# A change to a kernel

A Trainium2 kernel in Tile. Each change is traced through the code before it is run; then its result is given, and at the end why.

## The inputs

From the reference program:

~~~python
kernel_name = 'mk_adj_seq_d1_adj_256_870abe'
def setup_inputs(seed: int = 0):
    np.random.seed(seed)
    _w = jnp.asarray
    def _rec_inputs():
        import jax
        import jax.numpy as jnp
        _gk = jax.random.key(seed)
        x = -9.806e-05 + 1 * jax.random.normal(jax.random.fold_in(_gk, 1), (16, 1024, 256), jnp.float32)
        _a = jax.random.bernoulli(jax.random.fold_in(_gk, 2), 0.00390625, (1024, 1024))
        _a = jnp.logical_or(_a, jnp.swapaxes(_a, -1, -2))
        _a = jnp.logical_or(_a, jnp.eye(1024, dtype=bool))
        _af = _a.astype(jnp.float32)
        _af = _af * jax.random.uniform(jax.random.fold_in(_gk, 3), (1024, 1024), jnp.float32, 0.05, 0.189921)
        adj = _af
        return x, adj
    x, adj = _rec_inputs()
    def _L0_gnn_setup():
        import jax, jax.numpy as jnp
        import numpy as np
        B, C, D = (16, 128, 256)
        key = jax.random.key(seed)
        ks = jax.random.split(key, 12)
        s = 0.05
        return {'h_t': jax.random.normal(ks[0], (B, C, D), jnp.float32), 'A_a': jax.random.normal(ks[1], (C, C), jnp.float32) * s, 'A_m': jax.random.normal(ks[2], (C, C), jnp.float32) * s, 'W1': jax.random.normal(ks[3], (2 * D, D), jnp.float32) * s, 'b1': jax.random.normal(ks[4], (D,), jnp.float32) * s, 'W2': jax.random.normal(ks[5], (D, 1), jnp.float32) * s, 'b2': jax.random.normal(ks[6], (1,), jnp.float32) * s, 'Wa': jax.random.normal(ks[7], (D, D), jnp.float32) * s, 'ba': jax.random.normal(ks[8], (D,), jnp.float32) * s, 'Wm': jax.random.normal(ks[9], (D, D), jnp.float32) * s, 'bm': jax.random.normal(ks[10], (D,), jnp.float32) * s, 'beta1': jnp.float32(1.0), 'beta2': jnp.float32(1.0), 'beta3': jnp.float32(1.0)}
    _L0_gnn_all = _L0_gnn_setup()
    _L0_gnn_in = {k: v for k, v in _L0_gnn_all.items() if k in ('W1', 'b1', 'W2', 'b2', 'Wa', 'ba', 'Wm', 'bm', 'beta1', 'beta2', 'beta3', )}
    del _L0_gnn_all
    return {
        "x": x,
        "adj": adj,
        "L0_gnn_W1": _L0_gnn_in["W1"],
        "L0_gnn_b1": _L0_gnn_in["b1"],
        "L0_gnn_W2": _L0_gnn_in["W2"],
        "L0_gnn_b2": _L0_gnn_in["b2"],
        "L0_gnn_Wa": _L0_gnn_in["Wa"],
        "L0_gnn_ba": _L0_gnn_in["ba"],
        "L0_gnn_Wm": _L0_gnn_in["Wm"],
        "L0_gnn_bm": _L0_gnn_in["bm"],
        "L0_gnn_beta1": _L0_gnn_in["beta1"],
        "L0_gnn_beta2": _L0_gnn_in["beta2"],
        "L0_gnn_beta3": _L0_gnn_in["beta3"],
    }
~~~

## The kernel

This version passes the check below. Parts that the changes do not touch are left out, as marked.

~~~python
from contextlib import ExitStack
import concourse.bass as bass
import concourse.tile as tile
from concourse import bass_isa, mybir
from concourse._compat import with_exitstack
FP = mybir.dt.float32
FR = mybir.dt.float32r
I32 = mybir.dt.int32
AF = mybir.ActivationFunctionType
ALU = mybir.AluOpType
AX = mybir.AxisListType
P = 128
@with_exitstack
def kernel_body(
    ctx: ExitStack,
    tc: tile.TileContext,
    x: bass.AP,
    xT: bass.AP,
    adj: bass.AP,
    adjT: bass.AP,
    W1: bass.AP,
    b1: bass.AP,
# ... lines 23 to 32 left out
):
    nc = tc.nc
    B, N, D = x.shape
    NT = N // P
    DC = D // P
    GB = 4
    NG = B // GB
    GD = GB * D
    W = 64
    NW = P // W
    TW = 5
    E = TW * P
    S = 24
    U = W // 2
    V = 16
    FROM = [0, 11, 24, 37, 48]
    NEW = [0] + [v + V for v in FROM[:-1]]
    RC = 5 + S
    BIG = float(N * N)
    assert D == 256 and DC == 2 and NW == 2 and S % 8 == 0 and FROM[-1] + V == W and len(FROM) == TW
    const = ctx.enter_context(tc.tile_pool(name="const", bufs=1))
    dram = ctx.enter_context(tc.tile_pool(name="dram", bufs=1, space=bass.MemoryType.DRAM))
    table = [dram.tile([N, 2 * GD], FP, name=f"table{g}") for g in range(NG)]
    adj_flat = adjT.rearrange("v (u one) -> (v u) one", one=1)
    x_rows = x.rearrange("b n d -> n b d")
    xT_rows = xT.rearrange("b (c p) n -> p (b c) n", p=P)
    def load_rows(src, n, name, engine=nc.scalar, at_=None):
        t = const.tile([P, n], FP, name=name) if at_ is None else at_
        engine.dma_start(t, bass.AP(tensor=src.tensor, offset=src.offset, ap=[[0, P], [1, n]]))
        return t
    def load_weights(src, name, engine=nc.scalar):
        t = const.tile([P, DC, D], FP, name=name)
        engine.dma_start(t, src.rearrange("(c p) k -> p c k", p=P))
        return t
    w_u = load_weights(W1[0:D], "w_u")
    def fixed(shape, name, dt=FP):
        return const.tile(shape, dt, name=name)
    ones = fixed([P, 2], "ones")
    nc.vector.memset(ones[:, 0:1], 1.0)
    nc.vector.memset(ones[:, 1:2], -1.0)
    nc.scalar.activation(fixed([P, 2], "gated"), ones, AF.Sigmoid)
    ukey = fixed([P, N], "ukey")
    nc.vector.tensor_tensor_scan(ukey, ones[:, 0:1].to_broadcast([P, N]), ones[:, 1:2].to_broadcast([P, N]),
                                 float(N + 1), ALU.mult, ALU.add)
    upto = fixed([P, E], "upto")
    nc.vector.tensor_scalar(upto, ukey[:, :E], -1.0, float(N), ALU.mult, ALU.add)
    rows32 = fixed([P, 32], "rows32")
    nc.vector.transpose(rows32, upto[:, :32])
    row = rows32[:, 0:1]
    for q in range(1, P // 32):
        sl = slice(32 * q, 32 * q + 32)
        nc.vector.tensor_scalar(row[sl], row[sl], float(32 * q), None, ALU.add)
    late = fixed([P, 1], "late")
    nc.vector.tensor_scalar(late, row, float(W), None, ALU.is_ge)
    soon = fixed([P, 1], "soon")
    nc.vector.tensor_scalar(soon, row, float(W), None, ALU.is_lt)
    inw = fixed([P, 1], "inw")
    nc.vector.scalar_tensor_tensor(inw, late, -float(W), row, ALU.mult, ALU.add)
    bounds = fixed([P, 2, TW], "bounds")
    for j in range(TW):
        nc.gpsimd.memset(bounds[:, 0, j:j + 1], float(NEW[j]))
        nc.gpsimd.memset(bounds[:, 1, j:j + 1], float(FROM[j]))
    reached = fixed([P, TW], "reached")
    nc.vector.tensor_scalar(reached, bounds[:, 0, :], inw, None, ALU.is_le)
    start_ = fixed([P, TW], "start_")
    nc.vector.tensor_scalar(start_, upto[:, :TW], float(P), BIG, ALU.mult, ALU.add)
    nc.vector.tensor_tensor(start_, start_, reached, ALU.mult)
    nc.vector.tensor_scalar(start_, start_, -BIG, None, ALU.add)
    until = fixed([P, 1], "until")
    nc.vector.tensor_scalar(bounds[:, 1, :], bounds[:, 1, :], inw, None, ALU.is_le, ALU.add, accum_out=until)
    nc.vector.tensor_scalar(until, until, float(P), None, ALU.mult)
    place = fixed([P, TW, V], "place")
    for j in range(TW):
        nc.gpsimd.tensor_copy(place[:, j, :], upto[:, FROM[j]:FROM[j] + V])
    ident = fixed([P, P], "ident")
    nc.vector.tensor_scalar(ident, upto[:, :P], row, None, ALU.is_equal)
    slot, nth = fixed([P, E], "slot"), upto[:, :S]
    for j in range(TW):
        for half in range(2):
            nc.gpsimd.tensor_copy(
                slot[:, j * P + half * W:j * P + half * W + W].rearrange("p (e f g) -> p e f g", e=2, f=8),
                upto[:, j * P:(j + 1) * P].rearrange("p (e g half f) -> p half e f g", e=2, g=4, half=2)[:, half ^ j % 2])
    spot = fixed([P, 2], "spot")
    before = fixed([P, P], "before")
    for j in range(2):
        nc.vector.scalar_tensor_tensor(before, slot[:, j * P:(j + 1) * P], float(-j * P), ident, ALU.add, ALU.mult,
                                       accum_out=spot[:, j:j + 1])
    nc.vector.tensor_scalar(before, upto[:, :P], row, None, ALU.is_gt)
    nc.vector.tensor_scalar(before[:, W:], before[:, W:], late, None, ALU.mult)
    slot_of = fixed([P, NW, TW], "slot_of")
    for j in range(2):
        nc.vector.tensor_scalar(slot_of[:, 0, j::2], upto[:, j:TW:2], float(P), spot[:, j:j + 1], ALU.mult, ALU.add)
    nc.vector.tensor_copy(slot_of[:, 1, :], slot_of[:, 0, :])
    unit = fixed([P, P], "unit", FR)
    nc.vector.tensor_scalar(unit, upto[:, :P], 0.0, None, ALU.is_ge)
    edge = fixed([P, 1], "edge")
    nc.vector.tensor_scalar(edge, inw, 0.0, None, ALU.is_equal)
    def spread(parts, v):
        nc.vector.tensor_copy(parts, v)
        nc.vector.tensor_tensor(parts[W:], v[W:], parts[W:].bitcast(FP), ALU.subtract)
        nc.vector.tensor_scalar(parts, parts.bitcast(FP), edge, None, ALU.mult)
    b1_p = fixed([P, D], "b1_p", FR)
    bias_p = fixed([P, D], "bias_p", FR)
    uidx = const.tile([P, NT * NW, TW], I32, name="uidx")
    vidx = const.tile([P, NT * NW, TW], I32, name="vidx")
    val = const.tile([P, NT * NW, TW], FP, name="val")
    onehot = const.tile([P, NT * NW, TW, V], mybir.dt.bfloat16, name="onehot")
    whose = const.tile([P, NT * NW, E], mybir.dt.uint8, name="whose")
    thr = const.tile([P, NT], FP, name="thr")
    rest = const.tile([P, NT], FP, name="rest")
    nc.gpsimd.memset(val, 0.0)
    turns = const.tile([P, NT + 1], I32, name="turns")
    main = ctx.enter_context(ExitStack())
    gat = main.enter_context(tc.tile_pool(name="gat", bufs=1))
    one = main.enter_context(tc.tile_pool(name="one", bufs=1))
    big = main.enter_context(tc.tile_pool(name="big", bufs=2))
    hts = main.enter_context(tc.tile_pool(name="hts", bufs=1))
    wk = main.enter_context(tc.tile_pool(name="wk", bufs=3))
    lst = ExitStack()
    lists_done = lst.close
    lst = lst.enter_context(tc.tile_pool(name="lst", bufs=1))
    psc = main.enter_context(tc.tile_pool(name="psc", bufs=2, space=bass.MemoryType.PSUM))
    psa = main.enter_context(tc.tile_pool(name="psa", bufs=1, space=bass.MemoryType.PSUM))
    psm = main.enter_context(tc.tile_pool(name="psm", bufs=3, space=bass.MemoryType.PSUM))
    def small(name):
        return psm.tile([P, 512], FP, name="misc")
    def aside(vt):
        return psc.tile([P, GD], FP, name="pc") if vt < EARLY - 1 else small("pl")
    NF = 8
    at_slot, free = {}, list(range(NF))
    EARLY = 4
    fetched = []
    for i in range(NF):
        fetched.append(gat.tile([P, 2 * GD], FP, name=f"fetched{i}"))
    for unset in (fetched[NF - 3][:, :GD], fetched[NF - 2], fetched[NF - 1][:, GD:]):
        nc.gpsimd.memset(unset, 0.0)
    def lists(vt):
        key = fetched[vt + 1][:, :N] if vt < EARLY else lst.tile([P, N], FP, name="key", bufs=1)
        (nc.sync if vt < EARLY else nc.gpsimd).dma_start(key, adjT[vt * P:(vt + 1) * P, :])
        yield "load"
        R = lst.tile([P, RC], FP, name="R", bufs=4)
        top = R[:, 5:5 + S]
        count = lst.tile([P, 1], FP, name="count", bufs=4)
        unread = whose[:, vt * NW:(vt + 1) * NW, :].rearrange("p w e -> p (w e)")[:, :N]
        for c in range(0, N, N if vt < EARLY else N // 2):
            c = slice(c, c + (N if vt < EARLY else N // 2))
            nc.vector.scalar_tensor_tensor(key[:, c], key[:, c], 0.0, ukey[:, c], ALU.not_equal, ALU.mult)
            yield "op"
        yield "slot"
        nc.scalar.activation(unread, key, AF.Sign, accum_out=count)
        yield "cut"
        cand = lst.tile([P, N // P, 8], FP, name="cand", bufs=2)
        for c in range(N // P):
            nc.vector.max(cand[:, c, :], key[:, c * P:(c + 1) * P])
            if c < N // P - 1:
                yield "op"
        yield "cut"
        cut = lst.tile([P, 1], FP, name="cut", bufs=2)
        nc.vector.tensor_reduce(cut, cand[:, :, 7], AX.X, ALU.max)
        yield "op"
        keys = cand.rearrange("p c e -> p (c e)")
        nc.vector.scalar_tensor_tensor(keys, keys, cut, keys, ALU.is_ge, ALU.mult)
        yield "op"
        for s in range(0, S, 8):
            nc.vector.max(top[:, s:s + 8], keys)
            yield "op"
            if s + 8 < S:
                nc.vector.scalar_tensor_tensor(keys, keys, top[:, s + 7:s + 8], keys, ALU.is_lt, ALU.mult)
                yield "op"
        used = lst.tile([P, S], FP, name="used", bufs=4)
        nc.vector.tensor_scalar(used, top, 0.0, None, ALU.is_gt, ALU.add, accum_out=R[:, 0:1])
        yield "op"
        nc.vector.tensor_scalar(R[:, 2:3], row, float(N), float(vt * P * N), ALU.mult, ALU.add)
        yield "op"
        nc.vector.memset(R[:, 3:4], 1.0)
        yield "op"
        nc.vector.tensor_copy(R[:, 4:5], inw)
        yield "op"
        ahead_ = lst.tile([P, TW], FP, name="ahead", bufs=4)
        nc.vector.tensor_scalar(ahead_, reached, R[:, 0:1], None, ALU.mult)
        yield "step"
        pw = aside(vt)
        nc.tensor.matmul(pw[:, :TW], before, ahead_, start=True, stop=True)
        yield "wait"
        first = R[:, 1:2]
        from_ = lst.tile([P, TW], FP, name="from", bufs=4)
        nc.vector.tensor_tensor(from_, pw[:, :TW], start_, ALU.add)
        yield "op"
        nc.vector.tensor_reduce(first, from_, AX.X, ALU.max)
        yield "op"
        held = lst.tile([P, 1], FP, name="held", bufs=4)
        nc.vector.tensor_scalar(held, first, -1.0, until, ALU.mult, ALU.add)
        yield "op"
        nc.vector.tensor_scalar(held, held, 0.0, R[:, 0:1], ALU.max, ALU.min)
        yield "op"
        nc.vector.tensor_tensor(R[:, 0:1], held, first, ALU.add)
        yield "op"
        nc.vector.tensor_tensor(rest[:, vt:vt + 1], count, held, ALU.subtract)
        yield "cut"
        mark = lst.tile([P, E], FP, name="made", bufs=1)
        nc.vector.tensor_scalar(mark, slot, R[:, 0:1], None, ALU.is_lt)
        yield "op"
        none = lst.tile([P, 1], FP, name="none", bufs=4)
        nc.vector.tensor_scalar(none, held, 0.0, float(N + 1), ALU.is_equal, ALU.mult)
        yield "op"
        nc.vector.tensor_scalar(held, held, -1.0, None, ALU.add)
        yield "op"
        nc.vector.scalar_tensor_tensor(mark, slot, first, mark, ALU.is_ge, ALU.mult)
        yield "op"
        last = lst.tile([P, 1], FP, name="last", bufs=4)
        nc.vector.scalar_tensor_tensor(used, nth, held, top, ALU.is_equal, ALU.mult, accum_out=last)
        yield "op"
        nc.vector.tensor_tensor(thr[:, vt:vt + 1], last, none, ALU.add)
        yield "op"
        RR = lst.tile([P, NW, RC], FP, name="RR", bufs=2)
        few = lst.tile([P, E], mybir.dt.uint8, name="few", bufs=2)
        yield "slot"
        for w, mine in enumerate((soon, late)):
            nc.vector.tensor_scalar(RR[:, w, :], R, mine, None, ALU.mult)
        yield "step"
        nc.gpsimd.tensor_copy(few, mark)
        for w in range(NW):
            for h in range(2):
                nc.gpsimd.dma_start(whose[h * W:(h + 1) * W, vt * NW + w, :], few[w * W:(w + 1) * W])
        pe = aside(vt)
        for j in range(TW):
            nc.tensor.matmul(pe[:, j * NW * RC:(j + 1) * NW * RC], mark[:, j * P:(j + 1) * P],
                             RR.rearrange("p w r -> p (w r)"), start=True, stop=True)
        M = NW * TW
        L = lst.tile([P, M, RC], FP, name="L", bufs=2)
        nc.scalar.copy(L.rearrange("p (w j) r -> p w j r", w=NW),
                       pe[:, :M * RC].rearrange("p (j w r) -> p w j r", w=NW, r=RC))
        yield "wait"
        s_of = lst.tile([P, M], FP, name="s_of", bufs=2)
        nc.vector.tensor_tensor(s_of, slot_of.rearrange("p w j -> p (w j)"), L[:, :, 1], ALU.subtract)
        yield "op"
        eq = lst.tile([P, M, S], FP, name="eq", bufs=1)
        nc.vector.tensor_tensor(eq, nth.unsqueeze(1).to_broadcast([P, M, S]),
                                s_of.unsqueeze(2).to_broadcast([P, M, S]), ALU.is_equal)
        yield "op"
        nc.vector.tensor_tensor(eq, eq, L[:, :, 5:], ALU.mult)
        yield "op"
        k_of = lst.tile([P, M], FP, name="k_of", bufs=2)
        nc.vector.tensor_reduce(k_of, eq, AX.X, ALU.add)
        yield "op"
        sl = slice(vt * NW, (vt + 1) * NW)
        nc.vector.tensor_scalar(uidx[:, sl].rearrange("p w j -> p (w j)"), k_of, -1.0, float(N), ALU.mult, ALU.add)
        yield "op"
        nc.vector.tensor_tensor(k_of, L[:, :, 2], k_of, ALU.subtract)
        yield "op"
        nc.vector.scalar_tensor_tensor(k_of, L[:, :, 3], -BIG, k_of, ALU.mult, ALU.add)
        yield "op"
        nc.vector.tensor_scalar(vidx[:, sl].rearrange("p w j -> p (w j)"), k_of, BIG + N, None, ALU.add)
        yield "op"
        wanted.extend((i, j) for i in range(vt * NW, (vt + 1) * NW) for j in range(TW))
        yield "cut"
        col = L.rearrange("p (w j) r -> p w j r", w=NW)
        nc.vector.tensor_tensor(
            onehot[:, sl], place.unsqueeze(1).to_broadcast([P, NW, TW, V]),
            col[:, :, :, 4:5].to_broadcast([P, NW, TW, V]), ALU.is_equal)
    wanted = []
    def fetch_val(n):
        for i, j in wanted[:n]:
            nc.gpsimd.indirect_dma_start(
                out=val[:, i, j:j + 1], out_offset=None, in_=adj_flat,
                in_offset=bass.IndirectOffsetOnAxis(ap=vidx[:, i, j:j + 1], axis=0),
                bounds_check=N * N - 1, oob_is_err=False)
        del wanted[:n]
    longest = const.tile([P, NT], FP, name="longest")
    def count_rest():
        most = const.tile([P, 1], FP, name="most")
        nc.vector.tensor_reduce(most, longest, AX.X, ALU.max)
        nc.vector.tensor_copy(turns[:, :NT], longest)
        nc.vector.tensor_copy(turns[:, NT:], most)
    due = {}
    def after(step, f):
        due.setdefault(step, []).append(f)
    FIRST = 6
    order = [(g, vt) for some in (range(FIRST), range(FIRST, NT)) for g in range(2) for vt in some]
    again = [(g, vt) for g in range(2) for vt in range(FIRST, NT)]
    order += [(g, vt) for g in range(2, NG) for vt in range(NT)]
    hTs = {}
    NH = NT + 2
    def hT_places(pool, n, first=0):
        return [pool.tile([P, GB, DC, P], FP, name=f"hT{first + i}") for i in range(n)]
    hT_free = hT_places(hts, NH)
    def drop_hT(k, step=None):
        t = hTs.pop(k)
        if step is None:
            hT_free.append(t)
        else:
            after(step, lambda: hT_free.append(t))
    def load_hT(k, engine=nc.sync):
        g, nt = k
        hTs[k] = hT_free.pop(0)
        engine.dma_start(hTs[k].rearrange("p b c n -> p (b c) n"),
                         xT_rows[:, g * GB * DC:(g + 1) * GB * DC, nt * P:(nt + 1) * P])
    def load_halves(k, step):
        g, nt = k
        t = hTs[k] = hT_free.pop(0)
        for i in range(2):
            sl = slice(i * W, (i + 1) * W)
            after(step + i, lambda sl=sl: nc.gpsimd.dma_start(
                t[sl].rearrange("p b c n -> p (b c) n"),
                xT_rows[sl, g * GB * DC:(g + 1) * GB * DC, nt * P:(nt + 1) * P]))
    def copy_h(k, engine=nc.scalar):
        g, nt = k
        engine.dma_start(table[g][nt * P:(nt + 1) * P, GD:].rearrange("n (b d) -> n b d", b=GB),
                            x_rows[nt * P:(nt + 1) * P, g * GB:(g + 1) * GB, :])
    def half_product(p, hT, wt, h, begun):
        for bb in range(2):
            for i in range(DC):
                nc.tensor.matmul(p[:, bb * D:(bb + 1) * D], hT[:, 2 * h + bb, i, :], wt[:, i, :],
                                 start=(i == 0 and not begun), stop=(i == DC - 1), skip_group_check=begun)
    def add_row(p, parts):
        nc.tensor.matmul(p, unit, parts.unsqueeze(1).to_broadcast([P, 2, D]),
                         start=True, stop=False, skip_group_check=True)
    behind = []
    def copied(step, t, p):
        if step >= ROOM and step % T in BEHIND:
            behind.append((t, p))
        else:
            nc.scalar.copy(t, p)
    def rows(k, tab=None):
        g, nt = k
        for h in range(2):
            step = yield
            c = slice(2 * h * D, (2 * h + 2) * D)
            p = small("p")
            half_product(p, hTs[k], w_u, h, False)
            t = big.tile([P, 2 * D], FP, name=f"tab{h}") if tab is None else tab[:, c]
            copied(step, t, p)
# ... lines 365 to 371 left out
    def halves(k):
        X = cuts[k] = [big.tile([P, GD], FR, name="X", bufs=3)]
        if k >= APART:
            for h in range(2):
                step = yield
                c = slice(2 * h * D, (2 * h + 2) * D)
                p = small("p")
                add_row(p, b1_p)
                half_product(p, hTs[order[k]], w_v, h, True)
                nc.scalar.copy(X[0][:, c], p)
                step = yield
                nc.tensor.matmul(p, minus[0], X[0][:, c], start=False, stop=True, skip_group_check=True)
                if h == 0:
                    X.append(big.tile([P, GD], FR, name="X", bufs=3))
                copied(step, X[1][W:, c], X[0][W:, c].bitcast(FP))
                for w in range(NW):
                    copied(step, X[w][(1 - w) * W:(2 - w) * W, c], p[w * W:(w + 1) * W])
            return
        low = one.tile([P, GD], FP, name="low")
        for h in range(2):
            step = yield
            c = slice(2 * h * D, (2 * h + 2) * D)
            p = small("p")
            add_row(p, b1_p)
            half_product(p, hTs[order[k]], w_v, h, True)
            nc.scalar.copy(X[0][:, c], p)
            nc.scalar.copy(low[:, c], p)
        after(step + (2 if k else 1), lambda: nc.vector.tensor_tensor(low, low, X[0].bitcast(FP), ALU.subtract))
        step = yield
        X.append(big.tile([P, GD], FR, name="X", bufs=3))
        copied(step, X[1][W:], X[0][W:].bitcast(FP))
        for w in range(NW):
            step = yield
            copied(step, X[w][(1 - w) * W:(2 - w) * W], low[w * W:(w + 1) * W])
# ... lines 406 to 408 left out
    def do(step):
        for f in due.pop(step, ()):
            f()
    def go(gen, step):
        try:
            gen.send(step)
        except StopIteration:
            pass
    T = TW * NW
    BS = NG * NT
    EVS = 3
    ROOM, MORE, LISTS, AHEAD = 10, 3, 110, 14
    BEHIND = (5, 6, 7, 8)
    APART, minus = 24, []
    def where(n):
        k, s = divmod(n, T)
        w, j = divmod(s, TW)
        return k, *order[k], w, j
    def fetch(n):
        k, g, vt, w, j = where(n)
        at_slot[n] = free.pop(0)
        nc.gpsimd.indirect_dma_start(
            out=fetched[at_slot[n]], out_offset=None, in_=table[g],
            in_offset=bass.IndirectOffsetOnAxis(ap=uidx[:, vt * NW + w, j:j + 1], axis=0),
            bounds_check=N - 1, oob_is_err=False)
    def whole(pieces):
        return (said for said in pieces if said not in ("op", "slot"))
    made = [whole(lists(vt)) if vt < EARLY else lists(vt) for vt in range(NT)]
    turn = [(g, vt) for g in range(2) for vt in (*range(FIRST, NT), *range(FIRST))]
    tabs = [fetched[0][:, :GD], fetched[NF - 1][:, :GD], *(f[:, GD:] for f in fetched)]
    for i in range(NT):
        load_hT(turn[i])
        if i in (0, 1, 3, 5):
# ... lines 442 to 448 left out
    COPIES = 2
# ... lines 450 to 454 left out
    def load_mark(q):
        marks[q] = big.tile([P, E], FR, name="mark")
        nc.scalar.copy(marks[q], whose[:, order[q // NW][1] * NW + q % NW, :])
    def warm(times):
        acc = psa.tile([P, 2, D], FP, name="acc")
        for i in range(times):
            nc.tensor.matmul(acc, unit, b1_p.unsqueeze(1).to_broadcast([P, 2, D]), start=True, stop=True)
    m = 0
    piece = None
# ... lines 464 to 502 left out
    def scale_late():
        nc.vector.tensor_scalar(ba_b, ba_b, be2, None, ALU.mult)
        nc.vector.scalar_tensor_tensor(bias, bias, be3, ba_b, ALU.mult, ALU.add)
        spread(bias_p, bias)
        nc.vector.tensor_scalar(ba_c, ba_c, be2, None, ALU.mult)
        nc.vector.scalar_tensor_tensor(bias_c, bias_c, be3, ba_c, ALU.mult, ALU.add)
        nc.scalar.activation(w_a, w_a, AF.Copy, scale=be2)
        nc.scalar.activation(w_m, w_m, AF.Copy, scale=be3)
        hT_free.append(spare_)
    def expand(n):
        k, g, vt, w, j = where(n)
        pcs[n] = psc.tile([P, GD], FP, name="pc")
        for h in range(2):
            c = slice(2 * h * D, (2 * h + 2) * D)
            nc.tensor.matmul(pcs[n][:, c], marks[n // TW][:, j * P:(j + 1) * P], cuts[k][w][:, c],
                             start=True, stop=True)
    def left_adj(n):
        k, g, vt, w, j = where(n)
        i = vt * NW + w
        lefts[n] = wk.tile([P, 2 * GB - 1, V], FP, name="left", bufs=5)
        nc.scalar.activation(lefts[n][:, 1::GB, :],
                             onehot[:, vt * NW + w, j, :].unsqueeze(1).to_broadcast([P, GB // 2, V]),
                             AF.Copy, scale=val[:, vt * NW + w, j:j + 1])
    running = []
    def piece_of(r, n):
        said = next(r[0], None)
        if said is None:
            running.remove(r)
        else:
            r[1:] = said not in ("slot", "step"), n + {"load": 8, "wait": 2, "slot": 1, "step": 1}.get(said, 0)
    def fill(n, gap=True):
        for r in running:
            if r[1] == gap and r[2] <= n:
                piece_of(r, n)
                break
    def add(n):
        t = fetched[at_slot[n]][:, :GD]
        nc.vector.tensor_tensor(t, t, pcs.pop(n), ALU.add)
    def gate(n):
        t = fetched[at_slot[n]][:, :GD].rearrange("p (b d) -> p b d", b=GB)
        sc = wk.tile([P, GB], FP, name="sc")
# ... lines 544 to 547 left out
        gt = wk.tile([P, GB], FP, name="gt")
        nc.scalar.activation(gt, sc, AF.Sigmoid, bias=b2_b)
# ... lines 550 to 554 left out
    def aggregate(n):
        left, f = lefts.pop(n), fetched[at_slot[n]]
        i, r = divmod(n, 2)
        if r == 0:
            accs[i] = psa.tile([P, 2, D], FP, name="acc")
        for b in range(GB):
            nc.tensor.matmul(accs[i][b * 2 * V:(b + 1) * 2 * V, r, :],
                             left[:, 2 * b - b % 2:2 * b - b % 2 + 2].rearrange("p k v -> p (k v)"),
                             f[:, GD + b * D:GD + (b + 1) * D], start=(r == 0), stop=True, skip_group_check=True)
    def pair_end(i):
        evs[i] = one.tile([P, 2, D], FP, name=f"ev{i % EVS}")
        nc.scalar.copy(evs[i], accs.pop(i))
    def turn_over(k, w, q, step):
        if w == 0 and q == 0:
            LTs[k] = one.tile([P, GB, 2, DC, P], FP, name="LT")
        LT = LTs[k]
        apart = k == BS - 1 and w == NW - 1
        n = k * T + w * TW
        def turn(c, of, v0, v1):
            pt = small("pt").rearrange("p (k v) -> p k v", v=W)
            for j in of:
                i, r = divmod(n + j, 2)
                nc.tensor.matmul(pt[:, :, FROM[j]:FROM[j] + V], evs[i][:, r, c * P:(c + 1) * P], ident,
                                 is_transpose=True, start=(j == of[0]), stop=True, skip_group_check=True)
            copied(step, LT[:, :, :, c, w * W + v0:w * W + v1].rearrange("p b k v -> p (b k) v"), pt[:, :, v0:v1])
# ... lines 580 to 589 left out
        def times_h():
            m = LT.rearrange("p (b two) k c n -> p b (two k c) n", two=2)[:, :, DC:3 * DC, v]
            h = hTs[order[k]].rearrange("p (b two) c n -> p b (two c) n", two=2)[:, :, :, v]
            nc.vector.tensor_tensor(m, m, h, ALU.mult)
            if apart and q == 1:
                drop_hT(order[k])
        after(step + (1 if k == BS - 1 or w else 2), times_h)
    def block_end(k):
        g, vt = order[k]
# ... lines 599 to 602 left out
        for h in range(2):
# ... lines 604 to 616 left out
            o = big.tile([P, 2, D], FP, name="z", bufs=4)
# ... lines 618 to 624 left out
    def tail_rows(t, v, m, f):
        g, vt = order[BS - 1]
        for i in range(P // m):
            b = g * GB + i + (f * P // m if m == W else 0)
            yield hbs[BS - 1][i * m:(i + 1) * m, f, :], t[b, vt * P + v:vt * P + v + m, :]
    def tail(parts, step):
# ... lines 631 to 634 left out
        n = len(parts) * D
        nc.tensor.matmul(pz[:, :n], unit, bias_p.unsqueeze(1).to_broadcast([P, len(parts), D]),
                         start=True, stop=False, skip_group_check=True)
        for i, wt in enumerate((w_m, w_a)):
            for r in range(len(parts)):
                for d in range(DC):
                    for b in range(c):
                        bb = r * c + b
                        nc.tensor.matmul(pz[b * m:(b + 1) * m, r * D:(r + 1) * D], LT[:, bb, i if bb % 2 else 1 - i, d, v:v + m],
                                         wt[:, d, :], start=False, stop=(i == 1 and d == DC - 1), skip_group_check=True)
            if i == 0:
                step = yield
        def add():
            z = hb[:, f:f + len(parts), :]
            nc.vector.scalar_tensor_tensor(z, z, be1, pz[:, :n].rearrange("p (r d) -> p r d", d=D), ALU.mult, ALU.add)
            for part in parts:
                for i, (z, o) in enumerate(tail_rows(out, *part)):
                    (nc.scalar if i % 2 else nc.sync).dma_start(o, z)
        after(step + 1, add)
    advance = {0: (3,), 2: (3,), 4: (3,)}
    start_list = dict(zip((7, 14, 44, 82), range(EARLY, NT)))
    at, pending = {}, []
    def plan(blocks, ns):
        for k, pieces in zip(blocks, ns):
            pending.append((pieces[0], k))
            at.update((n, k) for n in pieces)
    plan(turn[NT:], ((2, 4), (8, 9), (10, 15), (19, 20), (25, 29), (30, 35), (39, 40), (45, 47)))
    for g, first in ((2, 60), (3, 140)):
        plan([(g, vt) for vt in range(NT)], ((first + 9 + 10 * i, first + 14 + 10 * i) for i in range(NT)))
    pending.extend((order.index(k) * T - T + 1, k) for k in again)
    pending.sort()
    begun = set(turn[:NT])
    end = ending = parts = piece = last = None
    def made_rows(n):
        nonlocal piece, last
        while pending and (pending[0][1] in hTs or hT_free and pending[0][0] - AHEAD <= n):
            k = pending.pop(0)[1]
# ... lines 672 to 676 left out
        if n in at:
            if at[n] != last:
                last = at[n]
                piece = rows(last)
                next(piece)
            go(piece, n)
# ... lines 683 to 722 left out
    def refill():
        nonlocal ahead
        while free and ahead < total:
            fetch(ahead)
            ahead += 1
    def gather_in(n):
        aggregate(n)
        free.append(at_slot.pop(n))
        refill()
        fetch_val(1 + (n % 3 == 0))
        if n % 2:
            ends.append(n // 2)
    def pair_ends():
        while ends:
            pair_end(ends.pop(0))
    done, ends = 0, []
    def gather_to(last_in):
        nonlocal done
        while done < min(last_in, total):
            gather_in(done)
            done += 1
    for n in range(total + 2):
# ... lines 745 to 752 left out
        if n >= ROOM:
            fill(n, False)
        if n < total - 3:
            products(n, k, s)
# ... lines 757 to 767 left out
        if n == 1:
            bias = load_rows(bm, D, "bias", nc.sync, spare[:, 1])
            ba_b = load_rows(ba, D, "ba_b", nc.sync, spare[:, 2])
            bias_c, ba_c = fixed([P, DC], "bias_c"), fixed([P, DC], "ba_c")
            nc.sync.dma_start(bias_c, bm.rearrange("(c p) -> p c", p=P))
            nc.sync.dma_start(ba_c, ba.rearrange("(c p) -> p c", p=P))
# ... lines 774 to 784 left out
        if n in start_list:
            running.append([made[start_list[n]], True, n])
            piece_of(running[-1], n)
        if n < ROOM:
            fill(n, False)
        if n == LISTS:
            assert not running and all(next(x, None) is None for x in made)
            lists_done()
            more = main.enter_context(tc.tile_pool(name="more", bufs=1))
            hT_free.extend(hT_places(more, MORE, NH))
            minus.append(more.tile([P, P], FR, name="minus"))
            nc.vector.tensor_scalar(minus[0], ident, -1.0, None, ALU.mult)
        if n == 120:
            nc.gpsimd.partition_all_reduce(longest, rest, P, bass_isa.ReduceOp.max)
            after(n + 12, count_rest)
    do(total + 2)
    assert not due and not hTs and all(next(x, None) is None for x in made)
    main.close()
    any_left = nc.values_load(turns[0:1, NT:NT + 1], min_val=0, max_val=N,
                              skip_runtime_bounds_check_because="a count of at most N")
    with tc.If(any_left > 0):
        with ExitStack() as s2:
            fb = s2.enter_context(tc.tile_pool(name="fb", bufs=1))
            fw = s2.enter_context(tc.tile_pool(name="fw", bufs=2))
            b1_f = load_rows(b1, D, "fb_b1", nc.sync, fb.tile([P, D], FP, name="fb_b1"))
            fps = s2.enter_context(tc.tile_pool(name="fps", bufs=1, space=bass.MemoryType.PSUM))
            for vt in range(NT):
                hb = fb.tile([P, B, D], FP, name="fb_h")
                nc.sync.dma_start(hb, x_rows[vt * P:(vt + 1) * P, :, :])
                pvb = fb.tile([P, B, D], FP, name="fb_pv")
                for b in range(B):
                    hT = fw.tile([P, DC, P], FP, name="fb_hT")
                    nc.sync.dma_start(hT, xT_rows[:, b * DC:(b + 1) * DC, vt * P:(vt + 1) * P])
                    pp = fps.tile([P, D], FP, name="fb_pp")
                    for c in range(DC):
                        nc.tensor.matmul(pp, hT[:, c, :], w_v[:, c, :], start=(c == 0), stop=(c == DC - 1))
                    nc.vector.tensor_tensor(pvb[:, b, :], pp, b1_f, ALU.add)
                adj_b = fb.tile([P, N], FP, name="fb_adj")
                nc.sync.dma_start(adj_b, adjT[vt * P:(vt + 1) * P, :])
                key = fb.tile([P, N], FP, name="fb_key")
                nc.vector.scalar_tensor_tensor(key, adj_b, 0.0, ukey, ALU.not_equal, ALU.mult)
                nc.vector.scalar_tensor_tensor(key, key, thr[:, vt:vt + 1], key, ALU.is_lt, ALU.mult)
                am = fb.tile([P, 2, B, D], FP, name="fb_am")
                nc.vector.memset(am, 0.0)
                f = fb.tile([P, 2 * GD], FP, name="fb_f")
                nc.vector.memset(f, 0.0)
                n_turns = nc.values_load(turns[0:1, vt:vt + 1], min_val=0, max_val=N,
                                         skip_runtime_bounds_check_because="a count of at most N")
                with tc.For_i(0, n_turns, 1):
                    top = fw.tile([P, 8], FP, name="fb_top")
                    nc.vector.max(top, key)
                    idx = fw.tile([P, 1], I32, name="fb_idx")
                    nc.vector.tensor_scalar(idx, top[:, 0:1], -1.0, float(N), ALU.mult, ALU.add)
                    v1 = fw.tile([P, 1], FP, name="fb_val")
                    pick = fw.tile([P, N], FP, name="fb_pick", bufs=1)
                    nc.vector.scalar_tensor_tensor(pick, ukey, top[:, 0:1], adj_b, ALU.is_equal, ALU.mult,
                                                   accum_out=v1)
                    nc.vector.scalar_tensor_tensor(key, key, top[:, 0:1], key, ALU.is_lt, ALU.mult)
                    for g in range(NG):
                        nc.gpsimd.indirect_dma_start(
                            out=f, out_offset=None, in_=table[g],
                            in_offset=bass.IndirectOffsetOnAxis(ap=idx, axis=0),
                            bounds_check=N - 1, oob_is_err=False)
                        sc = fw.tile([P, GB], FP, name="fb_sc")
                        for b in range(GB):
                            hid = fw.tile([P, D], FP, name="fb_hid")
                            nc.vector.tensor_tensor(hid, f[:, b * D:(b + 1) * D], pvb[:, g * GB + b, :], ALU.add)
                            nc.vector.scalar_tensor_tensor(hid, hid, 0.0, w2_b, ALU.max, ALU.mult,
                                                           accum_out=sc[:, b:b + 1])
                        wt = fw.tile([P, GB], FP, name="fb_wt")
                        nc.scalar.activation(wt, sc, AF.Sigmoid, bias=b2_b)
                        nc.vector.tensor_scalar(wt, wt, v1, None, ALU.mult)
                        for b in range(GB):
# ... lines 858 to 866 left out
                for b in range(B):
                    pt = fps.tile([P, 2, DC, P], FP, name="fb_pt")
                    lt = fw.tile([P, 2, DC, P], FP, name="fb_lt")
                    for k in range(2):
                        for c in range(DC):
                            nc.tensor.transpose(pt[:, k, c, :], am[:, k, b, c * P:(c + 1) * P], ident)
                    nc.vector.tensor_copy(lt, pt)
                    pz = fps.tile([P, D], FP, name="fb_pz")
                    for k, w in enumerate((w_m, w_a)):
                        for c in range(DC):
                            nc.tensor.matmul(pz, lt[:, k, c, :], w[:, c, :],
                                             start=(k == 0 and c == 0), stop=(k == 1 and c == DC - 1))
                    nc.vector.tensor_tensor(hb[:, b, :], pz, hb[:, b, :], ALU.add)
                nc.sync.dma_start(ob, hb)
_W = ["W1", "b1", "W2", "b2", "Wa", "ba", "Wm", "bm", "beta1", "beta2", "beta3"]
_OUTS = [((16, 1024, 256), "float32")]
def kernel(**inputs):
    import numpy as _np
    import concourse.bacc as _bacc
    import concourse.tile as _tile
    from concourse import mybir as _mybir
    from concourse.bass_utils import run_bass_kernel_spmd as _run
    nc = _bacc.Bacc("TRN2", target_bir_lowering=False, num_devices=1)
    x, adj = _np.asarray(inputs["x"]), _np.asarray(inputs["adj"])
    laid = {"x": x, "xT": x.transpose(0, 2, 1), "adj": adj, "adjT": adj.T}
# ... lines 892 to 895 left out
    for name, a in laid.items():
        a = _np.ascontiguousarray(a)
        arrays[f"in_{name}_dram"] = a
        args.append(nc.dram_tensor(f"in_{name}_dram", a.shape, _mybir.dt.from_np(a.dtype), kind="ExternalInput").ap())
    for i, (shape, dtype) in enumerate(_OUTS):
        dt = _mybir.dt.from_np(_np.dtype(dtype))
        args.append(nc.dram_tensor(f"out_{i}_dram", shape, dt, kind="ExternalOutput").ap())
# ... lines 903 to 907 left out
~~~

## The check

Each version is built for the chip and then run in the instruction-level simulator with its race detector on. The run must end, and the outputs must be finite and agree with the reference within bounds. A version can fail by a data race, a semaphore race, a deadlock, NaN or inf, wrong values, a read of memory that it has not written, or a refusal by the build. The simulator fills memory that was never written with NaN and refuses most reads of bytes that still belong to an earlier tile. Tile gives a tile its slot at its first write; tiles of one tag take their slots in the order in which the code first writes them, while other ready work may be reordered; a deadlock over slots is found when the kernel is built.

## Change 1, to the kernel above

~~~diff
--- before.py
+++ after.py
@@ -47,7 +47,7 @@
     V = 16
     FROM = [0, 11, 24, 37, 48]
     NEW = [0] + [v + V for v in FROM[:-1]]
-    RC = 5 + S
+    RC = 4 + S
     BIG = float(N * N)
     assert D == 256 and DC == 2 and NW == 2 and S % 8 == 0 and FROM[-1] + V == W and len(FROM) == TW
     const = ctx.enter_context(tc.tile_pool(name="const", bufs=1))
@@ -107,6 +107,10 @@
     ident = fixed([P, P], "ident")
     nc.vector.tensor_scalar(ident, upto[:, :P], row, None, ALU.is_equal)
     slot, nth = fixed([P, E], "slot"), upto[:, :S]
+    known = fixed([P, 3], "known")
+    nc.vector.tensor_scalar(known[:, 0:1], row, float(N), -BIG, ALU.mult, ALU.add)
+    nc.gpsimd.tensor_copy(known[:, 1:2], inw)
+    nc.gpsimd.memset(known[:, 2:3], float(N + 1))
     for j in range(TW):
         for half in range(2):
             nc.gpsimd.tensor_copy(
@@ -123,6 +127,7 @@
     for j in range(2):
         nc.vector.tensor_scalar(slot_of[:, 0, j::2], upto[:, j:TW:2], float(P), spot[:, j:j + 1], ALU.mult, ALU.add)
     nc.vector.tensor_copy(slot_of[:, 1, :], slot_of[:, 0, :])
+    nc.gpsimd.tensor_scalar(slot, slot, 0.5, None, ALU.add)
     unit = fixed([P, P], "unit", FR)
     nc.vector.tensor_scalar(unit, upto[:, :P], 0.0, None, ALU.is_ge)
     edge = fixed([P, 1], "edge")
@@ -140,6 +145,7 @@
     whose = const.tile([P, NT * NW, E], mybir.dt.uint8, name="whose")
     thr = const.tile([P, NT], FP, name="thr")
     rest = const.tile([P, NT], FP, name="rest")
+    taken = const.tile([P, NT], FP, name="taken")
     nc.gpsimd.memset(val, 0.0)
     turns = const.tile([P, NT + 1], I32, name="turns")
     main = ctx.enter_context(ExitStack())
@@ -166,20 +172,22 @@
         fetched.append(gat.tile([P, 2 * GD], FP, name=f"fetched{i}"))
     for unset in (fetched[NF - 3][:, :GD], fetched[NF - 2], fetched[NF - 1][:, GD:]):
         nc.gpsimd.memset(unset, 0.0)
+    Rs = [lst.tile([P, RC], FP, name=f"R{i}") for i in range(EARLY)]
+    for R in Rs:
+        nc.gpsimd.tensor_copy(R[:, 1:4], known)
     def lists(vt):
         key = fetched[vt + 1][:, :N] if vt < EARLY else lst.tile([P, N], FP, name="key", bufs=1)
         (nc.sync if vt < EARLY else nc.gpsimd).dma_start(key, adjT[vt * P:(vt + 1) * P, :])
         yield "load"
-        R = lst.tile([P, RC], FP, name="R", bufs=4)
-        top = R[:, 5:5 + S]
-        count = lst.tile([P, 1], FP, name="count", bufs=4)
+        R = Rs[vt % EARLY]
+        top = R[:, 4:]
         unread = whose[:, vt * NW:(vt + 1) * NW, :].rearrange("p w e -> p (w e)")[:, :N]
         for c in range(0, N, N if vt < EARLY else N // 2):
             c = slice(c, c + (N if vt < EARLY else N // 2))
             nc.vector.scalar_tensor_tensor(key[:, c], key[:, c], 0.0, ukey[:, c], ALU.not_equal, ALU.mult)
             yield "op"
         yield "slot"
-        nc.scalar.activation(unread, key, AF.Sign, accum_out=count)
+        nc.scalar.activation(unread, key, AF.Sign, accum_out=rest[:, vt:vt + 1])
         yield "cut"
         cand = lst.tile([P, N // P, 8], FP, name="cand", bufs=2)
         for c in range(N // P):
@@ -199,56 +207,38 @@
             if s + 8 < S:
                 nc.vector.scalar_tensor_tensor(keys, keys, top[:, s + 7:s + 8], keys, ALU.is_lt, ALU.mult)
                 yield "op"
-        used = lst.tile([P, S], FP, name="used", bufs=4)
-        nc.vector.tensor_scalar(used, top, 0.0, None, ALU.is_gt, ALU.add, accum_out=R[:, 0:1])
-        yield "op"
-        nc.vector.tensor_scalar(R[:, 2:3], row, float(N), float(vt * P * N), ALU.mult, ALU.add)
-        yield "op"
-        nc.vector.memset(R[:, 3:4], 1.0)
-        yield "op"
-        nc.vector.tensor_copy(R[:, 4:5], inw)
+        used = lst.tile([P, S + 1], FP, name="used", bufs=4)
+        many = lst.tile([P, 1], FP, name="many", bufs=4)
+        nc.vector.tensor_scalar(used[:, :S], top, 0.0, None, ALU.is_gt, ALU.add, accum_out=many)
         yield "op"
         ahead_ = lst.tile([P, TW], FP, name="ahead", bufs=4)
-        nc.vector.tensor_scalar(ahead_, reached, R[:, 0:1], None, ALU.mult)
+        nc.vector.tensor_scalar(ahead_, reached, many, None, ALU.mult)
         yield "step"
         pw = aside(vt)
-        nc.tensor.matmul(pw[:, :TW], before, ahead_, start=True, stop=True)
+        nc.tensor.matmul(pw[:, :TW], before, ahead_, start=True, stop=False)
+        nc.tensor.matmul(pw[:, :TW], ident, start_, start=False, stop=True)
         yield "wait"
-        first = R[:, 1:2]
-        from_ = lst.tile([P, TW], FP, name="from", bufs=4)
-        nc.vector.tensor_tensor(from_, pw[:, :TW], start_, ALU.add)
-        yield "op"
-        nc.vector.tensor_reduce(first, from_, AX.X, ALU.max)
-        yield "op"
-        held = lst.tile([P, 1], FP, name="held", bufs=4)
+        first = R[:, 0:1]
+        nc.vector.tensor_reduce(first, pw[:, :TW], AX.X, ALU.max)
+        yield "op"
+        held = taken[:, vt:vt + 1]
         nc.vector.tensor_scalar(held, first, -1.0, until, ALU.mult, ALU.add)
         yield "op"
-        nc.vector.tensor_scalar(held, held, 0.0, R[:, 0:1], ALU.max, ALU.min)
-        yield "op"
-        nc.vector.tensor_tensor(R[:, 0:1], held, first, ALU.add)
-        yield "op"
-        nc.vector.tensor_tensor(rest[:, vt:vt + 1], count, held, ALU.subtract)
+        nc.vector.tensor_scalar(held, held, 0.0, many, ALU.max, ALU.min)
+        yield "op"
+        span = lst.tile([P, 2], FP, name="span", bufs=4)
+        nc.vector.tensor_scalar(span[:, 0:1], held, 0.5, None, ALU.mult)
+        yield "op"
+        nc.vector.scalar_tensor_tensor(span[:, 1:2], held, -0.5, first, ALU.mult, ALU.subtract)
         yield "cut"
+        nc.vector.scalar_tensor_tensor(used, upto[:, :S + 1], held, R[:, 3:], ALU.is_equal, ALU.mult,
+                                       accum_out=thr[:, vt:vt + 1])
         mark = lst.tile([P, E], FP, name="made", bufs=1)
-        nc.vector.tensor_scalar(mark, slot, R[:, 0:1], None, ALU.is_lt)
-        yield "op"
-        none = lst.tile([P, 1], FP, name="none", bufs=4)
-        nc.vector.tensor_scalar(none, held, 0.0, float(N + 1), ALU.is_equal, ALU.mult)
-        yield "op"
-        nc.vector.tensor_scalar(held, held, -1.0, None, ALU.add)
-        yield "op"
-        nc.vector.scalar_tensor_tensor(mark, slot, first, mark, ALU.is_ge, ALU.mult)
-        yield "op"
-        last = lst.tile([P, 1], FP, name="last", bufs=4)
-        nc.vector.scalar_tensor_tensor(used, nth, held, top, ALU.is_equal, ALU.mult, accum_out=last)
-        yield "op"
-        nc.vector.tensor_tensor(thr[:, vt:vt + 1], last, none, ALU.add)
-        yield "op"
-        RR = lst.tile([P, NW, RC], FP, name="RR", bufs=2)
         few = lst.tile([P, E], mybir.dt.uint8, name="few", bufs=2)
         yield "slot"
-        for w, mine in enumerate((soon, late)):
-            nc.vector.tensor_scalar(RR[:, w, :], R, mine, None, ALU.mult)
+        nc.scalar.activation(mark, slot, AF.Abs, bias=span[:, 1:2])
+        nc.scalar.activation(mark, mark, AF.Sign, bias=span[:, 0:1], scale=-1.0)
+        nc.scalar.activation(mark, mark, AF.Relu)
         yield "step"
         nc.gpsimd.tensor_copy(few, mark)
         for w in range(NW):
@@ -256,21 +246,23 @@
                 nc.gpsimd.dma_start(whose[h * W:(h + 1) * W, vt * NW + w, :], few[w * W:(w + 1) * W])
         pe = aside(vt)
         for j in range(TW):
-            nc.tensor.matmul(pe[:, j * NW * RC:(j + 1) * NW * RC], mark[:, j * P:(j + 1) * P],
-                             RR.rearrange("p w r -> p (w r)"), start=True, stop=True)
+            for w in range(NW):
+                v = slice(w * W, (w + 1) * W)
+                nc.tensor.matmul(pe[:, (j * NW + w) * RC:(j * NW + w + 1) * RC], mark[v, j * P:(j + 1) * P], R[v],
+                                 start=True, stop=True)
         M = NW * TW
         L = lst.tile([P, M, RC], FP, name="L", bufs=2)
         nc.scalar.copy(L.rearrange("p (w j) r -> p w j r", w=NW),
                        pe[:, :M * RC].rearrange("p (j w r) -> p w j r", w=NW, r=RC))
         yield "wait"
         s_of = lst.tile([P, M], FP, name="s_of", bufs=2)
-        nc.vector.tensor_tensor(s_of, slot_of.rearrange("p w j -> p (w j)"), L[:, :, 1], ALU.subtract)
+        nc.vector.tensor_tensor(s_of, slot_of.rearrange("p w j -> p (w j)"), L[:, :, 0], ALU.subtract)
         yield "op"
         eq = lst.tile([P, M, S], FP, name="eq", bufs=1)
         nc.vector.tensor_tensor(eq, nth.unsqueeze(1).to_broadcast([P, M, S]),
                                 s_of.unsqueeze(2).to_broadcast([P, M, S]), ALU.is_equal)
         yield "op"
-        nc.vector.tensor_tensor(eq, eq, L[:, :, 5:], ALU.mult)
+        nc.vector.tensor_tensor(eq, eq, L[:, :, 4:], ALU.mult)
         yield "op"
         k_of = lst.tile([P, M], FP, name="k_of", bufs=2)
         nc.vector.tensor_reduce(k_of, eq, AX.X, ALU.add)
@@ -278,18 +270,16 @@
         sl = slice(vt * NW, (vt + 1) * NW)
         nc.vector.tensor_scalar(uidx[:, sl].rearrange("p w j -> p (w j)"), k_of, -1.0, float(N), ALU.mult, ALU.add)
         yield "op"
-        nc.vector.tensor_tensor(k_of, L[:, :, 2], k_of, ALU.subtract)
-        yield "op"
-        nc.vector.scalar_tensor_tensor(k_of, L[:, :, 3], -BIG, k_of, ALU.mult, ALU.add)
-        yield "op"
-        nc.vector.tensor_scalar(vidx[:, sl].rearrange("p w j -> p (w j)"), k_of, BIG + N, None, ALU.add)
+        nc.vector.tensor_tensor(k_of, L[:, :, 1], k_of, ALU.subtract)
+        yield "op"
+        nc.vector.tensor_scalar(vidx[:, sl].rearrange("p w j -> p (w j)"), k_of, BIG + N + vt * P * N, None, ALU.add)
         yield "op"
         wanted.extend((i, j) for i in range(vt * NW, (vt + 1) * NW) for j in range(TW))
         yield "cut"
         col = L.rearrange("p (w j) r -> p w j r", w=NW)
         nc.vector.tensor_tensor(
             onehot[:, sl], place.unsqueeze(1).to_broadcast([P, NW, TW, V]),
-            col[:, :, :, 4:5].to_broadcast([P, NW, TW, V]), ALU.is_equal)
+            col[:, :, :, 2:3].to_broadcast([P, NW, TW, V]), ALU.is_equal)
     wanted = []
     def fetch_val(n):
         for i, j in wanted[:n]:
@@ -795,6 +785,7 @@
             minus.append(more.tile([P, P], FR, name="minus"))
             nc.vector.tensor_scalar(minus[0], ident, -1.0, None, ALU.mult)
         if n == 120:
+            nc.vector.tensor_tensor(rest, rest, taken, ALU.subtract)
             nc.gpsimd.partition_all_reduce(longest, rest, P, bass_isa.ReduceOp.max)
             after(n + 12, count_rest)
     do(total + 2)
~~~

### Trace

1. The hunks, in order.
- `RC` goes from 29 to 28; shapes of `R`, `L` and the used width of `pe` follow.
- New `known` [P, 3]: `row*N - BIG`, `inw`, `N+1`.
- `slot += 0.5` on GpSimd, after `slot_of`.
- New const tile `taken` [P, NT].
- Four persistent tiles `Rs`, columns 1:4 filled from `known`; `top = R[:, 4:]`; the Sign count goes into `rest`.
- `many` replaces `R[:, 0:1]`; `start_` is added by a second matmul into `pw`; `first = R[:, 0:1]`; `held` lives in `taken`; new `span`; `thr` in one instruction; `mark` by three ScalarE activations; `RR` removed.
- The `pe` matmuls split by `w`: operands `mark[v, ...]` and `R[v]`, ten matmuls into one tile.
- `L` columns renumbered; `vidx` in two instructions.
- At `n == 120`, `rest -= taken`.

2. Constants. The scan gives `ukey[i] = N - i`, so `upto[i] = i` and `row` is the partition number. `known` is written in full before `tensor_copy(R[:, 1:4], known)`. The R layout is now 0 `first`, 1 `row*N - BIG`, 2 `inw`, 3 the value 1025, 4 to 27 `top` (24 columns, matching S). GpSimd touches only SBUF here. `slot` is read into `spot` before the added `0.5`; Tile tracks that write-after-read on the tile. The only later reader of `slot` is the new Abs.

3. Reuse of `Rs[vt % EARLY]`. List 4 rewrites columns 0 and 4:28 of `Rs[0]`; columns 1:4 do not depend on `vt`, since the `vt * P * N` term has moved into `vidx`. Columns 4:28 are written by the three `max` calls (s = 0, 8, 16) and column 0 by `tensor_reduce(first, ...)`, both before `R[v]` is read. Lists 0 and 4 share a tile, lists 4 to 7 use four different ones, so overlapping lists 4 and 5 (started at n = 7 and 14) do not share R.

4. The `pw` group. `matmul(pw[:, :TW], before, ahead_, start=True, stop=False)` writes 128 partitions by 5 columns and sets the written bits; `matmul(pw[:, :TW], ident, start_, start=False, stop=True)` adds `start_` onto the same columns. Both use all 128 rows. Values are integers up to 2^20 in size, exact in fp32. `tensor_reduce` takes one PSUM input on VectorE, which is legal. The result equals the old `from_`.

5. Is `mark` the same mask? `span0 = held/2`, `span1 = -held/2 - first`. Abs gives `|s + 0.5 - first - held/2|`; Sign of `held/2` minus that is positive when `first - 0.5 < s < first + held - 0.5`, that is `first <= s <= first + held - 1`. With first = 10, held = 3 the centre is 11.5: s = 10 gives distance 1, below 1.5, marked; s = 12 gives 1, marked; s = 13 gives 2, unmarked; s = 9 gives 2, unmarked. With held = 0 the distance is at least 0.5 and Relu gives 0. The edge is never hit exactly. The mask matches the old one.

6. `thr`. `upto[:, :S+1] == held` times `R[:, 3:]`, 25 columns on all three operands. held = 0 picks 1025, the old `none`; held = h picks `R[3+h] = top[h-1]`, the old `last`. `held <= many <= 24` keeps the index in range.

7. `vidx`, `uidx`, `onehot`. Marked slot: `row*N - BIG - k + BIG + N + vt*P*N = (vt*P + row)*N + N - k`, as before. Unmarked slot at vt = 0: `BIG + N`, out of bounds and skipped; at vt = 7: 1048576 + 1024 + 917504 = 1967104, below 2^24 and still out of bounds. `L[:, :, 0]` is `first`, `L[:, :, 2]` is `inw`, `L[:, :, 4:]` is `top`; each renumbering agrees with step 2.

8. `rest` and `taken`. All eight columns of each are written by lists that finish by `n == LISTS` (110), so the subtraction at n = 120 reads written data, and it precedes `partition_all_reduce` through the tile `rest`. The old in-place `held - 1` is gone, so `taken` keeps the true count.

9. Yields. The VectorE `thr` instruction now follows a "cut" and the activations follow a "slot"; the late lists have fewer pieces, so the assert at n = 110 is easier to meet. The start-up loop that advances lists 0 to 3 is left out. The yields that `whole` lets through are, before and after: load, cut, cut, step, wait, cut, step, wait, cut. That sequence is unchanged.

10. The split matmuls, by hand. `pe` is one tile: `psc.tile([P, GD])` for vt < 3, 1024 fp32, two banks, or `small("pl")`, 512 fp32, one bank. The outputs are:
- j = 0, w = 0: operands on partitions 0 to 63, columns 0:28, bytes 0 to 111.
- j = 0, w = 1: operands on partitions 64 to 127, columns 28:56, bytes 112 to 223.
- j = 2, w = 1: columns 140:168.
- j = 4, w = 1: columns 252:280, ending at byte 1119.
All ten outputs lie in the first 2 KiB bank of `pe`. `mark[v, j*P:(j+1)*P]` has 128 columns, so each matmul writes all 128 partitions, all four quadrants. The values are right in principle: contracting over 64 rows with `R[v]` equals contracting over 128 rows with the masked `RR`.

11. Are neighbouring matmuls on different row tiles? The Trainium skill, "TensorE: Matmul & The Clock Gate", states that the row position of a tile comes from the partition where the operands start, and that matmuls in distinct row groups run concurrently, starting a few nanoseconds apart. So w = 0 runs on array rows 0 to 63 and w = 1 on rows 64 to 127, alternating five times. The old code used `mark[:, ...]` and `RR` over all 128 rows, a single full tile.

12. Is anything between them? The Trainium skill, "PSUM — Partial Sum Buffer", states that different row tiles cannot access one bank at the same time, that software has to synchronise them, and that two such writes of one tiling mode into one bank and quadrant raise the collision error at four or more fp32 columns; here each has 28. Disjoint columns do not help. Between two TensorE instructions Tile gives queue order only, and in-order start and end does not prevent overlap. The loop `for w in range(NW):` holds only the slice and the matmul: no wait, no yield, no second PSUM tile. The w = 1 matmul has its inputs `mark` and `R` ready at the same time as w = 0. The first pair of list 0 already collides in the bank.

13. Weighing. Steps 2 to 9 find the arithmetic equivalent and every new read preceded by its write; SBUF growth is tens of bytes per partition. The one fault is the pair of TensorE writes from row tiles 0 and 64 into one bank of `pe`, present on every schedule, first at vt = 0, j = 0. The printed lines show no size or operand rule broken, so a refusal at build ranks lower. The forecast is a PSUM bank conflict reported as a data race.

Verdict before the run: it fails with a data race (chance of passing: 14 in 100).

### Result

The version failed with a data race.

~~~text
PsumBankConflict: PSUM bank conflict (core 0): PE WRITE(pc_367) and the earlier PE WRITE(pc_367) both use PSUM bank 2, partitions 0-31, and nothing orders them: the earlier instruction is PE instruction #39 and engine PE is only synchronized with PE instructions through #30. PSUM collision: two Tensor Engine matmuls from different row tiles (stationary operands at SBUF partitions 0 and 64, tiling mode 64x128) write the same PSUM bank quadrant (partitions 0-127 and 0-127) without ordering. The PE array runs different row tiles of one tiling mode concurrently; on trn2 this is NRT error 1004 (PSUM_COLLISION) at 4 or more fp32 columns per matmul and silently wrong sums at 1-2 columns.
Prior Instruction I-368 :  PE Matmult wait:S[Pool_49]>=33 out=[dt.float32@pc_367_set:[[1024, 128], [1, 28]]] in=[dt.float32@R0_194_set:[[28, 64], [1, 28]], dt.float32@made_330_set:[[640, 64], [1, 128]]] start_tensor_calc=True stop_tensor_calc=True tile_size=(64, 128) tile_position=(0, 0) 
Current Instruction I-369 :  PE Matmult out=[dt.float32@pc_367_set+28:[[1024, 128], [1, 28]]] in=[dt.float32@R0_194_set+1792:[[28, 64], [1, 28]], dt.float32@made_330_set+40960:[[640, 64], [1, 128]]] start_tensor_calc=True stop_tensor_calc=True tile_size=(64, 128) tile_position=(64, 0) 
~~~

## Trying a fix

Step 12 found this fault: I-368 and I-369 are the `w` = 0 and `w` = 1 matmuls at `j` = 0, on row tiles 0 and 64, both in `pc_367`, bank 2. The repair must give each row tile its own PSUM tile, evacuated before the next is taken.

~~~diff
--- before.py
+++ after.py
@@ -245,14 +245,14 @@
             for h in range(2):
                 nc.gpsimd.dma_start(whose[h * W:(h + 1) * W, vt * NW + w, :], few[w * W:(w + 1) * W])
-        pe = aside(vt)
-        for j in range(TW):
-            for w in range(NW):
-                v = slice(w * W, (w + 1) * W)
-                nc.tensor.matmul(pe[:, (j * NW + w) * RC:(j * NW + w + 1) * RC], mark[v, j * P:(j + 1) * P], R[v],
-                                 start=True, stop=True)
         M = NW * TW
         L = lst.tile([P, M, RC], FP, name="L", bufs=2)
-        nc.scalar.copy(L.rearrange("p (w j) r -> p w j r", w=NW),
-                       pe[:, :M * RC].rearrange("p (j w r) -> p w j r", w=NW, r=RC))
+        for w in range(NW):
+            v = slice(w * W, (w + 1) * W)
+            pe = aside(vt)
+            for j in range(TW):
+                nc.tensor.matmul(pe[:, j * RC:(j + 1) * RC], mark[v, j * P:(j + 1) * P], R[v],
+                                 start=True, stop=True)
+            nc.scalar.copy(L[:, w * TW:(w + 1) * TW, :],
+                           pe[:, :TW * RC].rearrange("p (j r) -> p j r", r=RC))
         yield "wait"
         s_of = lst.tile([P, M], FP, name="s_of", bufs=2)
~~~

Two live tiles never share a bank, and a reused slot waits for the ScalarE copy that read the other row tile, so no pair stays unordered. `L` keeps its order, `w` then `j`, with 140 columns per copy. The new risk is one more claim on `pc` or `misc` slots per list; each is freed by a copy that needs no later PSUM tile, so a deadlock looks unlikely. A value fault hidden until now weighs more. Chance of passing: 85 in 100.

The patched version passed the check.

The run confirms that the conflict is gone and that the build finds no deadlock over slots; it was not run on a chip. The patch cures the fault: each row tile gets its own PSUM tile. "The repair must give each row tile its own PSUM tile, evacuated before the next is taken" is too strong: a masked product over all 128 rows would also do, and two live tiles need no evacuation between them. The patch gives up the single copy into `L`.

## Why change 1 failed

The deciding rule is in the Trainium skill, "PSUM — Partial Sum Buffer": TensorE writes from different row tiles of one tiling mode must not reach one bank and quadrant without synchronisation. A chip would meet the fault: that page gives error 1004 from four fp32 columns per matmul, and these have 28 (not run on a chip). Before the change, `mark[:, j * P:(j + 1) * P]` and the masked `RR` used all 128 rows, so there was no second row tile.

The trace in hindsight. The forecast was right. Steps 10 to 12 decided it, and they hold. Step 9 rested partly on the left-out start-up loop and on a guess about the assert at n = 110. The result settles that the build accepts the change and that the assert holds; the patched version keeps the arithmetic of steps 2 to 8 unchanged and the split product of step 10, which bears them out in the simulator for these inputs, except for `thr` of step 6: the printed code reads `thr` only under `tc.If(any_left > 0)`, and the run does not show whether that branch was taken. The same holds for the subtraction of step 8: in the printed code `rest` reaches the output only through `turns`, which decides whether that branch runs and for how many turns. Step 13's "SBUF growth is tens of bytes per partition" is true of the pool `const` alone, which gains `known` and `taken`, 64 bytes with padding; the pool `lst` shrinks by more than that, mainly because `RR` is gone.

To carry over. When matmuls of one tiling mode run on different row tiles, because their operands start at different partitions (here 0 and 64), check whether they write the same PSUM bank and quadrant with no synchronisation between them; disjoint columns and queue order do not separate different row tiles of one tiling mode.
